# A change to a kernel

A Trainium2 kernel in Tile for eight cores. Each change is traced through the code before it is run; then its result is given, and at the end why.

## The inputs

From the reference program:

~~~python
kernel_name = 'mk_conv_seq_d1_conv_nhwc768_1b4fcf'
_drawn_inputs = setup_float32
def setup_float32(seed: int = 0):
    np.random.seed(seed)
    _w = jnp.asarray
    def _rec_inputs():
        import jax
        import jax.numpy as jnp
        _gk = jax.random.key(0)
        x = -4.65e-05 + 0.9999 * jax.random.normal(jax.random.fold_in(_gk, 1), (4, 128, 128, 768), jnp.float32)
        return x
    x = _rec_inputs()
    def _L0_conv_setup():
        import jax, jax.numpy as jnp
        import numpy as np
        HIDDEN = 768
        NUM_BLOCKS = 8
        BLOCK = HIDDEN // NUM_BLOCKS
        FACTOR = 1
        LAMBDA = 0.01
        SCALE = 0.02
        def _softshrink(v, lam):
            return jnp.sign(v) * jnp.maximum(jnp.abs(v) - lam, 0.0)
        key = jax.random.key(0)
        k0, k1, k2, k3, k4 = jax.random.split(key, 5)
        B, H, W, C = (4, 128, 128, HIDDEN)
        x = jax.random.normal(k0, (B, H, W, C), dtype=jnp.float32)
        w1 = SCALE * jax.random.normal(k1, (2, NUM_BLOCKS, BLOCK, BLOCK * FACTOR), dtype=jnp.float32)
        b1 = SCALE * jax.random.normal(k2, (2, NUM_BLOCKS, BLOCK * FACTOR), dtype=jnp.float32)
        w2 = SCALE * jax.random.normal(k3, (2, NUM_BLOCKS, BLOCK * FACTOR, BLOCK), dtype=jnp.float32)
        b2 = SCALE * jax.random.normal(k4, (2, NUM_BLOCKS, BLOCK), dtype=jnp.float32)
        return {'x': x, 'w1': w1, 'b1': b1, 'w2': w2, 'b2': b2}
    _L0_conv_all = _L0_conv_setup()
    _L0_conv_in = {k: v for k, v in _L0_conv_all.items() if k in ('w1', 'b1', 'w2', 'b2', )}
    del _L0_conv_all
    return {
        "x": x,
        "L0_conv_w1": _L0_conv_in["w1"],
        "L0_conv_b1": _L0_conv_in["b1"],
        "L0_conv_w2": _L0_conv_in["w2"],
        "L0_conv_b2": _L0_conv_in["b2"],
    }
def setup_float32(seed=0):
    import zlib
    import numpy as np
    out = dict(_drawn_inputs(seed))
    spreads = {}
    factors = {'L0_conv_b1': 8.0}
    for name, (base, spread) in spreads.items():
        noise = np.random.default_rng([zlib.crc32(name.encode()), seed]).standard_normal(out[name].shape)
        drawn = base * np.exp(spread * noise) if base else spread * noise
        out[name] = jnp.asarray(drawn.astype(out[name].dtype))
    for name, factor in factors.items():
        out[name] = (out[name] * factor).astype(out[name].dtype)
    return out
def setup_inputs():
    return {k: jnp.asarray(v).astype(jnp.bfloat16) for k, v in setup_float32(0).items()}
~~~

## The kernel

This version passes the check below.

~~~python
import numpy as np
import ml_dtypes
import concourse.bass as bass
from concourse import mybir
from concourse.replica_groups import get_cc_xor_peer_info
BF = mybir.dt.bfloat16
F32 = mybir.dt.float32
ALU = mybir.AluOpType
ACTF = mybir.ActivationFunctionType
POOL = mybir.EngineType.Pool
SP = mybir.EngineType.SP
PE = mybir.EngineType.PE
ACT = mybir.EngineType.Activation
DVE = mybir.EngineType.DVE
N = 128
C = 96
CH = 768
LAM = 0.01
NB = 4
def input_shard_spec():
    blk = ("core_a", "core_b", "hbm")
    return {
        "L0_conv_w1": (None, blk, None, None),
        "L0_conv_b1": (None, blk, None),
        "L0_conv_w2": (None, blk, None, None),
        "L0_conv_b2": (None, blk, None),
    }
def _tables():
    th = 2 * np.pi / N
    s = 1 / np.sqrt(N)
    k = np.arange(N)
    kw = np.arange(65)
    ho = np.arange(1, 64)
    a = th * np.outer(k, kw)
    fwe = np.stack([np.cos(a), -np.sin(a)], -1).reshape(N, 130) * s
    fwo = np.stack([-np.sin(a), -np.cos(a)], -1).reshape(N, 130) * s
    rc = np.concatenate([np.cos(th * np.outer(kw, k)), np.sin(th * np.outer(ho, k))], 0) * s
    rc[0] *= 0.5
    rc[64] *= 0.5
    r5 = np.concatenate([np.cos(th * np.outer(k, kw)), np.sin(th * np.outer(k, ho))], 1) * s
    a2 = th * np.outer(np.arange(64), k)
    sg = (-1.0) ** k
    fe = np.stack([2 * np.cos(a2), -2 * np.sin(a2)], 1) * s
    fo = np.stack([2 * np.sin(a2), 2 * np.cos(a2)], 1) * s
    fe[0, 0], fe[0, 1] = s, sg * s
    fo[0, 0], fo[0, 1] = -sg * s, s
    eye = np.eye(N)
    flip = eye[(-k) % N]
    parts = {
        "fwe": fwe, "fwo": fwo, "rc": rc, "r5": r5,
        "fe": fe.reshape(N, N), "fo": fo.reshape(N, N),
        "me": (eye + flip) / 2, "md": (eye - flip) / 2, "mdn": -(eye - flip) / 2,
        "ih": eye / 2, "ihn": -eye / 2,
    }
    offs, o = {}, 0
    for n, v in parts.items():
        offs[n] = (o, o + v.shape[1])
        o += v.shape[1]
    return np.concatenate(list(parts.values()), 1).astype(ml_dtypes.bfloat16), offs
def kernel(tc, ins, outs):
    nc = tc.nc
    x, out = ins["x"], outs[0]
    tab, offs = _tables()
    xw = x.rearrange("b h w c -> b w h c")
    ow = out.rearrange("b h w c -> b w h c")
    with (
        tc.sbuf_pool(name="const", bufs=1) as cpool,
        tc.sbuf_pool(name="big", bufs=1) as big,
        tc.sbuf_pool(name="gs", bufs=3) as gsp,
        tc.sbuf_pool(name="sh", bufs=2) as shp,
        tc.sbuf_pool(name="qs", bufs=2) as qsp,
        tc.psum_pool(name="ps", bufs=8) as pp,
    ):
        ct = cpool.tile([N, tab.shape[1]], BF, name="ct")
        hi = np.float32(ml_dtypes.bfloat16(-LAM))
        lamt = np.repeat([[hi], [-LAM - hi]], 192, 1).astype(ml_dtypes.bfloat16)
        ind = np.zeros((1, N, 130), ml_dtypes.bfloat16)
        ind[0, 0] = 1
        tabd = nc.inline_tensor(tab, name="dft_tables")
        T = {n: ct[:, a:b] for n, (a, b) in offs.items()}
        wm = cpool.tile([C + 1, 2, 192], BF, name="wm")
        w4r = cpool.tile([C + 3, 192], BF, name="w4r")
        w4i = cpool.tile([C, 192], BF, name="w4i")
        xfs = [big.tile([N, N, C], BF, name=f"xf{i}") for i in range(2)]
        a1 = big.tile([C + 1, N, 130], BF, name="a1")
        nc.gpsimd.dma_start(out=a1[C:C + 1], in_=nc.inline_tensor(ind, name="row0_mask")[:, :, :])
        osp = big.tile([N, N, C], BF, name="osp")
        eo = big.tile([N, C, N], BF, name="eo")
        spec = big.tile([N, 384], BF, name="spec")
        o1s = [big.tile([C + 3, 2, 2, N], BF, name=f"o1_{i}") for i in range(3)]
        for t in o1s:
            nc.gpsimd.memset(t[C:C + 3], 1.0)
        rts = [big.tile([N, 17, C], BF, name=f"rt{i}") for i in range(4)]
        hx = big.tile([N, 17, C], BF, name="hx")
        stages = [big.tile([N, 8, CH], BF, name=f"stage{i}") for i in range(NB)]
        busy = {"A": 0.0, "V": 0.0}
        def evac(dst, src, n):
            if busy["A"] + n / 1.2 + 52 <= busy["V"] + n / 0.96 + 65:
                busy["A"] += n / 1.2 + 52
                nc.scalar.copy(dst, src)
            else:
                busy["V"] += n / 0.96 + 65
                nc.vector.tensor_copy(dst, src)
        def keep_warm(n):
            ps = pp.tile([N, 512], F32, name="ps")
            for _ in range(n):
                nc.tensor.matmul(ps[:, 0:260], lhsT=ct[:, 0:N], rhs=ct[:, 0:260], start=True, stop=True)
        raws = {}
        folded = []
        off = {e: e.partition_id() * C for e in (nc.sync,)}
        def rows(e, u, a, b, c=None):
            return xw[u, :, a:b, bass.ds(off[e], C) if c is None else slice(c, c + C)]
        def span(q):
            lo = 8 * q + 1
            return [(0, lo, lo + 8), (8, 121 - lo, 129 - lo)] + ([(16, 0, 1)] if q == 7 else [])
        segs = [(8 * q + 1, 8) for q in range(7)] + [(57, 4), (61, 4)]
        def fetch0(q):
            lo, k = segs[q]
            n = 3 if q == 8 else k
            if q == 8:
                nc.sync.dma_start(out=osp[:, 0:1, :], in_=rows(nc.sync, 0, 0, 1))
            nc.sync.dma_start(out=osp[:, lo:lo + k, :], in_=rows(nc.sync, 0, lo, lo + k))
            nc.sync.dma_start(out=osp[:, 129 - lo - n:129 - lo, :], in_=rows(nc.sync, 0, 129 - lo - n, 129 - lo))
        def fold0(q):
            lo, k = segs[q]
            n = 3 if q == 8 else k
            xf = xfs[0]
            ra, rv = osp[:, lo:lo + k, :], osp[:, 128 - lo:128 - lo - k:-1, :]
            nc.vector.tensor_add(xf[:, lo:lo + k, :], ra, rv)
            nc.vector.tensor_sub(xf[:, 64 + lo:64 + lo + n, :], ra[:, 0:n], rv[:, 0:n])
            if q == 8:
                nc.gpsimd.tensor_add(xf[:, 0:1, :], osp[:, 0:1, :], osp[:, 0:1, :])
            busy["V"] += 110 * k
        def fetch(u, q):
            rt = rts[q % 4]
            if u == 1:
                for p, h, e in span(q):
                    nc.sync.dma_start(out=rt[:, p:p + e - h, :], in_=rows(nc.sync, u, h, e))
            raws[u, q] = rt[:, 0:8, :], rt[:, 15:7:-1, :], rt[:, 16:17, :]
        def fold(u, q):
            xf = xfs[u % 2]
            lo = 8 * q + 1
            n = 7 if q == 7 else 8
            ra, rv, r0 = raws.pop((u, q))
            ds = []
            ds.append((nc.gpsimd if u == 1 else nc.vector).tensor_add(xf[:, lo:lo + 8, :], ra, rv))
            ds.append(nc.gpsimd.tensor_sub(xf[:, 64 + lo:64 + lo + n, :], ra[:, 0:n], rv[:, 0:n]))
            if q == 7:
                ds.append(nc.gpsimd.tensor_add(xf[:, 0:1, :], r0, r0))
            folded.extend(ds)
            if u > 1:
                busy["V"] += 450
        def s1(u, q):
            xf = xfs[u % 2]
            lo, k = segs[q] if u == 0 else (8 * q + 1, 8)
            end = lo + k == 65
            ev = list(range(lo, lo + k))
            od = list(range(64 + lo, 64 + lo + k - end))
            groups = [lst[g:g + 3] for lst in (ev, od) for g in range(0, len(lst), 3)] + ([[0]] if end else [])
            for g in groups:
                ps = pp.tile([N, 512], F32, name="ps")
                for i, r in enumerate(g):
                    fw = T["fwe"] if r < 65 else T["fwo"]
                    nc.tensor.matmul(ps[0:C, i * 130:(i + 1) * 130], lhsT=xf[:, r, :], rhs=fw, start=True, stop=True)
                m = len(g)
                evac(a1[0:C, g[0]:g[0] + m, :], ps[0:C, 0:m * 130].rearrange("p (a b) -> p a b", a=m), m * 130)
                yield 67 * m
        def mix(kws, gs):
            m = len(kws)
            ps = pp.tile([N, 512], F32, name="ps")
            for i, kw in enumerate(kws):
                o = ps[:, i * 192:(i + 1) * 192]
                nc.tensor.matmul(o, lhsT=a1[:, :, 2 * kw], rhs=wm[:, 0, :], start=True, stop=False)
                nc.tensor.matmul(o, lhsT=a1[0:C, :, 2 * kw + 1], rhs=wm[0:C, 1, :], start=False, stop=True)
            evac(gs[:, 0:m * 192], ps[:, 0:m * 192], m * 192)
        def hdft(m, gs, o1):
            ps = pp.tile([N, 512], F32, name="ps")
            for ri in range(2):
                for i in range(m):
                    nc.tensor.matmul(ps[0:C, (ri * m + i) * N:(ri * m + i + 1) * N],
                                     lhsT=gs[:, i * 192 + ri * C:i * 192 + (ri + 1) * C], rhs=T["rc"],
                                     start=True, stop=True)
            busy["A"] += m * 213 + 52
            nc.scalar.activation(o1[0:C, :, 0:m, :], ps[0:C, 0:2 * m * N].rearrange("p (r a b) -> p r a b", r=2, a=m),
                                 ACTF.Relu)
        def mlp(m, o1):
            ps = pp.tile([N, 512], F32, name="ps")
            for i in range(m):
                o = ps[:, i * 192:(i + 1) * 192]
                nc.tensor.matmul(o, lhsT=o1[:, 0, i, :], rhs=w4r[:], start=True, stop=False)
                nc.tensor.matmul(o, lhsT=o1[0:C, 1, i, :], rhs=w4i[:], start=False, stop=True)
            sh = shp.tile([N, 384], BF, name="sh")
            busy["A"] += m * 160 + 52
            nc.scalar.activation(sh[:, 0:m * 192], ps[:, 0:m * 192], ACTF.Relu)
            return ps, sh
        def shrink(m, dst, ps, sh):
            busy["V"] += m * 200 + 65
            nc.vector.scalar_tensor_tensor(dst, ps[:, 0:m * 192], 2 * LAM, sh[:, 0:m * 192], op0=ALU.add, op1=ALU.min)
        def loop(u):
            todo = [(0, 64)] + [(k, k + 1) for k in range(1, 63, 2)] + [(63,)]
            n = len(todo)
            of = osp[:].rearrange("p s c -> p (s c)")
            gst, o1t, vt = {}, {}, {}
            for i in range(n + 5):
                if 0 <= i - 5:
                    kws = todo[i - 5]
                    dst = spec[:] if i == 5 else of[:, 2 * kws[0] * C:2 * (kws[0] + len(kws)) * C]
                    shrink(len(kws), dst, *vt.pop(i - 5))
                if i == 8:
                    special()
                if i < n:
                    gst[i] = gsp.tile([N, 384], BF, name="gs")
                    mix(todo[i], gst[i])
                if 0 <= i - 2 < n:
                    o1t[i - 2] = o1s[(u * n + i) % 3]
                    hdft(len(todo[i - 2]), gst.pop(i - 2), o1t[i - 2])
                if 0 <= i - 4 < n:
                    vt[i - 4] = mlp(len(todo[i - 4]), o1t.pop(i - 4))
                yield 1050 if 4 <= i < n else 700
        def special():
            ps = pp.tile([N, 512], F32, name="ps")
            r0, i0, r6, i6 = (spec[:, j * C:(j + 1) * C] for j in range(4))
            nc.tensor.matmul(ps[:, 0:C], lhsT=T["me"], rhs=r0, start=True, stop=False)
            nc.tensor.matmul(ps[:, 0:C], lhsT=T["mdn"], rhs=i6, start=False, stop=True)
            nc.tensor.matmul(ps[:, C:2 * C], lhsT=T["md"], rhs=i0, start=True, stop=False)
            nc.tensor.matmul(ps[:, C:2 * C], lhsT=T["me"], rhs=r6, start=False, stop=True)
            evac(osp[:, 0:2, :], ps[:, 0:2 * C].rearrange("p (a b) -> p a b", a=2), 192)
        def s5(u):
            busy["A"] = busy["V"] = max(busy.values())
            for g in range(0, C, 4):
                ps = pp.tile([N, 512], F32, name="ps")
                for i in range(4):
                    nc.tensor.matmul(ps[:, i * N:(i + 1) * N], lhsT=osp[:, :, g + i], rhs=T["r5"], start=True, stop=True)
                for a in ((0, 2) if g >= C - 8 else (0,)):
                    k = 2 if g >= C - 8 else 4
                    evac(eo[:, g + a:g + a + k, :], ps[:, a * N:(a + k) * N].rearrange("p (a b) -> p a b", a=k), k * N)
                yield
        def s6(u, j):
            xf = xfs[u % 2]
            st = stages[(u * 16 + j) % NB]
            last = j == 15
            h0 = 4 * j + 1
            nq = 3 if last else 4
            eoh = eo[:].rearrange("p c s -> p s c")
            def half(fm, im, col, row, n):
                ps = pp.tile([N, 512], F32, name="ps")
                nc.tensor.matmul(ps[:, 0:n * C], lhsT=T[fm], rhs=eoh[:, col:col + n, :], start=True, stop=False)
                nc.tensor.matmul(ps[:, 0:n * C], lhsT=T[im], rhs=xf[:, row:row + n, :], start=False, stop=True)
                return ps
            P = half("fe", "ih", h0, h0, 4)
            Q = half("fo", "ihn", 64 + h0, 64 + h0, nq)
            busy["A"] += 372
            busy["V"] += 930
            pv = P[:, 0:4 * C].rearrange("p (a b) -> p a b", a=4)
            qs = qsp.tile([N, 4, C], F32, name="qs")
            nc.scalar.copy(qs[:, 0:nq, :], Q[:, 0:nq * C].rearrange("p (a b) -> p a b", a=nq))
            qv = qs[:, 0:nq, :]
            nc.vector.tensor_sub(st[:, 0:nq, 0:C], pv[:, 0:nq], qv)
            if last:
                nc.scalar.copy(st[:, 3:4, 0:C], pv[:, 3:4])
                nc.vector.tensor_add(st[:, 6:3:-1, 0:C], pv[:, 0:nq], qv)
                Z = half("fe", "ih", 0, 0, 1)
                nc.scalar.copy(st[:, 7:8, 0:C], Z[:, 0:C].unsqueeze(1))
            else:
                nc.vector.tensor_add(st[:, 7:3:-1, 0:C], pv, qv)
        with tc.collective(replica_groups=[list(range(8))], shared_outs=[s[:] for s in stages + rts], sems=2 * NB + 4) as cc:
            arr, crd, axs = cc.sems[:NB], cc.sems[NB:2 * NB], cc.sems[2 * NB:]
            pieces = [(u, q) for u in (2, 3) for q in range(8)]
            helper = {p: 1 + k % 7 for k, p in enumerate(pieces)}
            load_at, push_at, take_at, fold_at = {}, {}, {}, {}
            for u, q in pieces:
                i0 = 16 * (u - 2)
                load_at.setdefault(i0 + 2 * q, []).append((u, q))
                push_at.setdefault(i0 + max(4, 2 * q + 2), []).append((u, q))
                take_at.setdefault(i0 + max(4, 2 * q + 2) + 2, []).append((u, q))
                fold_at.setdefault(i0 + max(6, 2 * q + 5), []).append((u, q))
            stores = {}
            def send(u, j):
                i = u * 16 + j
                b = i % NB
                st = stages[b]
                h0 = 4 * j + 1
                for arm in tc.SwitchCoreId([POOL, SP], n=128):
                    r = arm.logical % 8
                    if r:
                        p = get_cc_xor_peer_info(arm.logical, r)
                        for v, q in load_at.get(i, ()):
                            for a, h, e in span(q):
                                nc.sync.dma_start(out=rts[q % 4][:, a:a + e - h, :], in_=rows(nc.sync, v, h, e, r * C))
                            if helper[v, q] == r:
                                for a, h, e in span(q):
                                    nc.sync.dma_start(out=hx[:, a:a + e - h, :], in_=rows(nc.sync, v, h, e, 0))
                        if i >= NB:
                            cc.wait_inc(crd[b], 1, block_collective=True)
                        cc.remote_dma_fused([bass.RemoteDMATransfer(
                            dma_engine_mask=p.peer_dma_mask,
                            pieces=[([st[:, q, 0:C]],
                                     [bass.Dst(st[:, q, r * C:(r + 1) * C], rid=p.peer_routing_id, pnc=p.peer_pid,
                                               write_sem=arr[b].sem)]) for q in range(8)])])
                        for v, q in push_at.get(i, ()):
                            if helper[v, q] == r:
                                m = 17 if q == 7 else 16
                                cc.remote_dma_fused([bass.RemoteDMATransfer(
                                    dma_engine_mask=p.peer_dma_mask,
                                    pieces=[([hx[:, 0:m, :]], [bass.Dst(rts[q % 4][:, 0:m, :], rid=p.peer_routing_id,
                                                                        pnc=p.peer_pid, write_sem=axs[q % 4].sem)])])])
                    else:
                        cc.wait_entry_barrier(synchronizes=[st[:]])
                        tot = sum(bin(get_cc_xor_peer_info(arm.logical + q, q).peer_dma_mask).count("1")
                                  for q in range(1, 8))
                        cc.wait_inc(arr[b], tot, acquire=[st[:]])
                        if j == 15:
                            stores.setdefault((i, arm.logical), []).append(nc.sync.dma_start(out=ow[u, :, 61:68, :], in_=st[:, 0:7, :]))
                            stores.setdefault((i, arm.logical), []).append(nc.sync.dma_start(out=ow[u, :, 0:1, :], in_=st[:, 7:8, :]))
                        else:
                            stores.setdefault((i, arm.logical), []).append(nc.sync.dma_start(out=ow[u, :, h0:h0 + 4, :], in_=st[:, 0:4, :]))
                            stores.setdefault((i, arm.logical), []).append(nc.sync.dma_start(out=ow[u, :, 125 - h0:129 - h0, :], in_=st[:, 4:8, :]))
                        for v, q in take_at.get(i, ()):
                            k = helper[v, q]
                            m = get_cc_xor_peer_info(arm.logical + k, k).peer_dma_mask
                            cc.wait_inc(axs[q % 4], bin(m).count("1"), acquire=[rts[q % 4][:]])
            def credit(i):
                if i < 0 or i + NB >= 64:
                    return
                b = i % NB
                for arm in tc.SwitchCoreId([POOL], n=128):
                    if arm.logical % 8 == 0:
                        ps = [get_cc_xor_peer_info(arm.logical, q) for q in range(1, 8)]
                        used, ts = 0, []
                        for p in sorted(ps, key=lambda p: bin(p.peer_dma_mask).count("1")):
                            m = p.peer_dma_mask & ~used
                            m &= -m
                            used |= m
                            ts.append(bass.RemoteDMATransfer(dma_engine_mask=m, dsts=[bass.Dst(
                                None, rid=p.peer_routing_id, pnc=p.peer_pid, write_sem=crd[b].sem)]))
                        sig = cc.remote_dma_fused(ts)
                        for d in stores[i, arm.logical] + folded:
                            tc.add_manual_dep(sig.ins, d.ins.name, mybir.DependencyInfo(
                                mybir.DependencyClass.Sync, mybir.DependencyReason.DATA), reason="stage chunk stored")
                folded.clear()
            def first(u):
                for q in range(8):
                    yield from s1(u, q)
                yield from loop(u)
            def main():
                for q in range(9):
                    fetch0(q)
                nc.sync.dma_start(out=ct[:, 260:], in_=tabd[:, 260:])
                fold0(0)
                for q in range(9):
                    if q < 8:
                        fold0(q + 1)
                    run(s1(0, q))
                    keep_warm(4 if q < 6 else 2 if q < 8 else 6)
                at = (2, 3, 4, 5, 12, 16, 20, 24)
                ahead = first(1)
                for k, _ in enumerate(loop(0)):
                    if k >= 33:
                        keep_warm((2, 3, 4, 5, 9)[k - 33])
                    for q in range(8):
                        if k == at[q]:
                            fetch(1, q)
                        if k == at[q] + 7:
                            fold(1, q)
                run(s5(0))
                for u in range(4):
                    total, done = (0, 0) if u == 3 else (128 * 67 + 33 * 1050 + 4 * 700, 0)
                    g = (ahead if u == 0 else first(u + 1)) if u < 3 else iter(())
                    for j in range(16):
                        s6(u, j)
                        send(u, j)
                        credit(u * 16 + j - 2)
                        while done < total * j / 14 and not (u and j < 4 and done > 67 * (96 if j < 2 else 112)):
                            d = next(g, None)
                            if d is None:
                                break
                            done += d
                        for v, q in fold_at.get(u * 16 + j, ()):
                            fetch(v, q)
                            fold(v, q)
                    for _ in g:
                        pass
                    if u < 3:
                        run(s5(u + 1))
            def run(g):
                for _ in g:
                    pass
            nc.scalar.preload_act_table(ACTF.Relu)
            nc.scalar.dma_start(out=ct[:, 0:260], in_=tabd[:, 0:260])
            w1, w2 = ins["L0_conv_w1"], ins["L0_conv_w2"]
            b1, b2 = ins["L0_conv_b1"], ins["L0_conv_b2"]
            for p in range(2):
                nc.gpsimd.dma_start(out=wm[0:C, 0, p * C:(p + 1) * C], in_=w1[p, 0])
                nc.gpsimd.dma_start(out=wm[C:C + 1, 0, p * C:(p + 1) * C], in_=b1[p])
                nc.gpsimd.dma_start(out=w4r[0:C, p * C:(p + 1) * C], in_=w2[p, 0])
                nc.gpsimd.dma_start(out=w4r[C:C + 1, p * C:(p + 1) * C], in_=b2[p])
            nc.gpsimd.tensor_copy(wm[0:C, 1, C:], wm[0:C, 0, 0:C])
            nc.gpsimd.tensor_scalar_mul(wm[0:C, 1, 0:C], wm[0:C, 0, C:], -1.0)
            nc.gpsimd.tensor_copy(w4i[:, C:], w4r[0:C, 0:C])
            nc.gpsimd.tensor_scalar_mul(w4i[:, 0:C], w4r[0:C, C:], -1.0)
            nc.gpsimd.tensor_scalar_mul(wm[C:C + 1, 0, :], wm[C:C + 1, 0, :], 2 * N ** 0.5)
            nc.gpsimd.dma_start(out=w4r[C + 1:C + 3, :], in_=nc.inline_tensor(lamt, name="lam_rows")[:, :])
            with tc.manual_schedule(engines={PE, ACT, DVE}):
                main()
~~~

## The check

Each version is built for the chip and then run in the instruction-level simulator with its race detector on. The run must end, and the outputs must be finite and agree with the reference within bounds. A version can fail by a data race, a semaphore race, a deadlock, NaN or inf, wrong values, a read of memory that it has not written, or a refusal by the build. The simulator fills memory that was never written with NaN and refuses most reads of bytes that still belong to an earlier tile. Tile gives a tile its slot at its first write; tiles of one tag take their slots in the order in which the code first writes them, while other ready work may be reordered; a deadlock over slots is found when the kernel is built.

## Change 1, to the kernel above

~~~diff
--- before.py
+++ after.py
@@ -292,18 +292,15 @@
                                     nc.sync.dma_start(out=hx[:, a:a + e - h, :], in_=rows(nc.sync, v, h, e, 0))
                         if i >= NB:
                             cc.wait_inc(crd[b], 1, block_collective=True)
-                        cc.remote_dma_fused([bass.RemoteDMATransfer(
-                            dma_engine_mask=p.peer_dma_mask,
-                            pieces=[([st[:, q, 0:C]],
-                                     [bass.Dst(st[:, q, r * C:(r + 1) * C], rid=p.peer_routing_id, pnc=p.peer_pid,
-                                               write_sem=arr[b].sem)]) for q in range(8)])])
+                        pieces = [([st[:, q, 0:C]],
+                                   [bass.Dst(st[:, q, r * C:(r + 1) * C], rid=p.peer_routing_id, pnc=p.peer_pid,
+                                             write_sem=arr[b].sem)]) for q in range(8)]
                         for v, q in push_at.get(i, ()):
                             if helper[v, q] == r:
                                 m = 17 if q == 7 else 16
-                                cc.remote_dma_fused([bass.RemoteDMATransfer(
-                                    dma_engine_mask=p.peer_dma_mask,
-                                    pieces=[([hx[:, 0:m, :]], [bass.Dst(rts[q % 4][:, 0:m, :], rid=p.peer_routing_id,
-                                                                        pnc=p.peer_pid, write_sem=axs[q % 4].sem)])])])
+                                pieces.append(([hx[:, 0:m, :]], [bass.Dst(rts[q % 4][:, 0:m, :], rid=p.peer_routing_id,
+                                                                          pnc=p.peer_pid, write_sem=axs[q % 4].sem)]))
+                        cc.remote_dma_fused([bass.RemoteDMATransfer(dma_engine_mask=p.peer_dma_mask, pieces=pieces)])
                     else:
                         cc.wait_entry_barrier(synchronizes=[st[:]])
                         tot = sum(bin(get_cc_xor_peer_info(arm.logical + q, q).peer_dma_mask).count("1")
@@ -315,29 +312,28 @@
                         else:
                             stores.setdefault((i, arm.logical), []).append(nc.sync.dma_start(out=ow[u, :, h0:h0 + 4, :], in_=st[:, 0:4, :]))
                             stores.setdefault((i, arm.logical), []).append(nc.sync.dma_start(out=ow[u, :, 125 - h0:129 - h0, :], in_=st[:, 4:8, :]))
+                        credit(i - 2, arm)
                         for v, q in take_at.get(i, ()):
                             k = helper[v, q]
                             m = get_cc_xor_peer_info(arm.logical + k, k).peer_dma_mask
                             cc.wait_inc(axs[q % 4], bin(m).count("1"), acquire=[rts[q % 4][:]])
-            def credit(i):
+                folded.clear()
+            def credit(i, arm):
                 if i < 0 or i + NB >= 64:
                     return
                 b = i % NB
-                for arm in tc.SwitchCoreId([POOL], n=128):
-                    if arm.logical % 8 == 0:
-                        ps = [get_cc_xor_peer_info(arm.logical, q) for q in range(1, 8)]
-                        used, ts = 0, []
-                        for p in sorted(ps, key=lambda p: bin(p.peer_dma_mask).count("1")):
-                            m = p.peer_dma_mask & ~used
-                            m &= -m
-                            used |= m
-                            ts.append(bass.RemoteDMATransfer(dma_engine_mask=m, dsts=[bass.Dst(
-                                None, rid=p.peer_routing_id, pnc=p.peer_pid, write_sem=crd[b].sem)]))
-                        sig = cc.remote_dma_fused(ts)
-                        for d in stores[i, arm.logical] + folded:
-                            tc.add_manual_dep(sig.ins, d.ins.name, mybir.DependencyInfo(
-                                mybir.DependencyClass.Sync, mybir.DependencyReason.DATA), reason="stage chunk stored")
-                folded.clear()
+                ps = [get_cc_xor_peer_info(arm.logical, q) for q in range(1, 8)]
+                used, ts = 0, []
+                for p in sorted(ps, key=lambda p: bin(p.peer_dma_mask).count("1")):
+                    m = p.peer_dma_mask & ~used
+                    m &= -m
+                    used |= m
+                    ts.append(bass.RemoteDMATransfer(dma_engine_mask=m, dsts=[bass.Dst(
+                        None, rid=p.peer_routing_id, pnc=p.peer_pid, write_sem=crd[b].sem)]))
+                sig = cc.remote_dma_fused(ts)
+                for d in stores[i, arm.logical] + folded:
+                    tc.add_manual_dep(sig.ins, d.ins.name, mybir.DependencyInfo(
+                        mybir.DependencyClass.Sync, mybir.DependencyReason.DATA), reason="stage chunk stored")
             def first(u):
                 for q in range(8):
                     yield from s1(u, q)
@@ -356,7 +352,7 @@
                 ahead = first(1)
                 for k, _ in enumerate(loop(0)):
                     if k >= 33:
-                        keep_warm((2, 3, 4, 5, 9)[k - 33])
+                        keep_warm((2, 3, 4, 5, 3)[k - 33])
                     for q in range(8):
                         if k == at[q]:
                             fetch(1, q)
@@ -369,7 +365,6 @@
                     for j in range(16):
                         s6(u, j)
                         send(u, j)
-                        credit(u * 16 + j - 2)
                         while done < total * j / 14 and not (u and j < 4 and done > 67 * (96 if j < 2 else 112)):
                             d = next(g, None)
                             if d is None:
~~~

### Trace

**Step 1. The hunks in order.**
- Hunk 1, push side (`r != 0`): the stage push and the helper push of `hx` become one `remote_dma_fused` with 8 or 9 pieces. It touches `st`, `hx`, the peer's `stages` and `rts`, and `arr[b]` and `axs[q % 4]`.
- Hunk 2, receive side (`r == 0`): `credit(i - 2, arm)` now runs inside the `[POOL, SP]` switch, after the stores and before the `axs` waits.
- Hunk 2, second part: `folded.clear()` moves from the end of `credit` to the end of `send`. The `SwitchCoreId([POOL])` of `credit` goes.
- Hunk 3: the last `keep_warm` count goes from 9 to 3.
- Hunk 4: the call of `credit` after `send` goes.

**Step 2. Can one helper have two pieces to append in one trip?** `helper = 1 + k % 7`. At i=4 both (2,0) and (2,1) are pushed, by helpers 1 and 2. At i=20 (3,0) and (3,1) have k=8 and 9, so helpers 2 and 3. Every other push trip within one batch has one piece. At i=16, (2,7) alone is pushed (k=7, helper 1). The list is therefore 8 or 9 long.

Is `hx` loaded before it is sent? Piece k=0 is loaded at i=0 and sent at i=4; k=7 is loaded at i=14 and sent at 16. Those loads are `nc.sync.dma_start(out=hx...)` in the same program, and the fused send names `hx[:, 0:m, :]` as a source, so Tile sees the read after write. Helper 1 next loads k=14, (3,6), at i=28, after the send of k=7. Nothing overlaps.

**Step 3. Do the counts still fit?** The receiver expects `tot`, the sum of popcounts of the seven masks, although each old transfer had eight pieces naming `arr[b].sem`. So increments were one per engine per transfer, not per piece. The new transfer names two semaphores, and the receiver expects popcount on `axs` as well. Whether the builder writes each distinct semaphore once per engine, or insists on one semaphore per transfer, is decided inside `remote_dma_fused`, which is not printed. The printed lines show a per-`Dst` `write_sem`, which is consistent with two. This stays a residual risk, not a finding.

**Step 4. Does the credit's new place make a cycle?** In `send(2)` core 0 waits `arr[2]`, issues stores of chunk 2, then credits chunk 0, which needs only `stores[0]`. Peers push chunk 2 without any credit, as `i >= NB` is false. In `send(4)` core 0 waits for chunk 4; peers need credit 0, sent in `send(2)`. In `send(6)` the credit for 4 precedes the wait on `axs[0]`; the push of (2,0) was at i=4. At the end, `send(61)` calls `credit(59)`, 59+4=63, issued; `send(62)` returns early with 60. Chunk 63 waits for credit 59. No cycle follows.

`stores[i, arm.logical]` for chunk i-2 was filled two sends earlier under the same key, so the lookup holds. The 16 arms with `logical % 8 == 0` all use `folded` before the clear, which stands after the arm loop.

**Step 5. What does a credit protect?** It frees stage b, and through `+ folded` it also frees `rts`: a helper's write into core 0's `rts[q % 4]` follows `cc.wait_inc(crd[b], ...)` only. For steady state take fold (2,0): it is emitted after `send(6)`. `credit(5)`, called in `send(7)`, depends on it. The next write of `rts[0]` is the push of (2,4) at i=10, after the helper's wait at i=9 for credit 5. Ordered. For (2,7): folded after `send(19)`, named by `credit(18)` in `send(20)`; `rts[3]` is next written by (3,3) at i=24, after the wait at 22. Ordered.

**Step 6. And the first trips?** `folded` holds the operations of `fold(1, 0)` to `fold(1, 7)`, appended during `loop(0)` at k = 9 to 31, before any `send`. In the old code `credit(-2)` and `credit(-1)` returned at `if i < 0` before reaching `folded.clear()`. The list lived until `credit(0)`, which took all of it as Sync dependencies.

In the new code `send(0)` calls `credit(-2, arm)`, which returns, and then `send` runs `folded.clear()`. At `send(2)`, `credit(0, arm)` finds an empty list. The folds of image 1 are named by no credit at all.

**Step 7. Which accesses lose their order?** On core 0 `fold(1, 4)` reads `rts[0]` and `fold(1, 5)` reads `rts[1]`. The helpers for (2,0) and (2,1) write `rts[0]` and `rts[1]` at i=4, after credit 0. `rts[2]` (fold (1,6)) is written at i=6 and `rts[3]` (fold (1,7)) at i=8.

**Step 8. Is there another path from those folds to credit 0?**
- SP: `fetch(1, 7)` reuses `rts[3]` and so waits for `fold(1, 3)`; the stores come later on SP. That covers folds 0 to 3, not 4 to 7.
- PE and DVE: `s1(1, q)` reads `xfs[1]`. With `total` about 46026, the advance after j=1 stops near 3287, about 49 rows, within q=0 to q=3. It reaches no row of fold (1,4) before `send(2)`. `s6(0, 0..2)` reads `xfs[0]` only.
- The `arr` wait and `wait_entry_barrier(synchronizes=[st[:]])` speak of the stage.
- So program order may put them first, but POOL is not in `manual_schedule`, so the scheduler may order it. The Trainium skill's GPSIMD page says consecutive Pool instructions are no barrier between the Q7 cores: completion gates only what waits on the instruction's semaphore.

So Pool issue order does not establish that all partitions of `rts[0]` have been read when the credit leaves. The dependency that supplied that wait was in `folded`, now cleared.

**Step 9. Remaining place.** `keep_warm(3)` takes one `ps` slot as with 9; its matmuls are unread. Closed.

**Step 10. Weighing.** The dropped dependency stands on every schedule: the remote write of `rts[0]` at i=4 against core 0's Pool reads in `fold(1, 4)`, ordered by nothing but issue on one queue. In time the folds lie far ahead, so values would likely be right; a race detector should object first. What could spare it is a detector that counts Pool issue order as completion. The two-semaphore transfer is the second risk. The forecast is a data race on `rts`.

Verdict before the run: it fails with a data race (chance of passing: 33 in 100).

### Result

The version failed with a data race.

~~~text
concourse.bass_interp.WorkerRaceCondition: Worker process crashed during simulation: 1 (exit code 1)
Worker 1 raised bass_rust.RaceCondition: Multi-core race on rt1_130: prior op issued by core 0, current op issued by core 2 (detected on core 0)
WRITE(rt1_130) without proper synchronization with prior op READ(rt1_130) which is core 0 Pool instruction #36, but this WRITE is only synchronized with core 0 Pool instructions through #32.
Prior Instruction I-961 :  PL TensorTensor out=[dt.bfloat16@xf1_117_set+10080:[[12288, 128], [1, 768]]] in=[dt.bfloat16@rt1_130_set:[[1632, 128], [1, 768]], dt.bfloat16@rt1_130_set+1440:[[1632, 128], [-96, 8], [1, 96]]] op=AluOpType.subtract  update:S[Pool_88]++1 layer=timed_kernel
Current Instruction I-2937 :  PL RemoteDMAHostgenTriggerAnt wait:S[monotonic_255]>=R[Pool_monotonic_255_cnt] out=[dt.bfloat16@stage0_134_set+192:[[6144, 128], [1, 96]], dt.bfloat16@stage0_134_set+960:[[6144, 128], [1, 96]], dt.bfloat16@stage0_134_set+1728:[[6144, 128], [1, 96]], dt.bfloat16@stage0_134_set+2496:[[6144, 128], [1, 96]], dt.bfloat16@stage0_134_set+3264:[[6144, 128], [1, 96]], dt.bfloat16@stage0_134_set+4032:[[6144, 128], [1, 96]], dt.bfloat16@stage0_134_set+4800:[[6144, 128], [1, 96]], dt.bfloat16@stage0_134_set+5568:[[6144, 128], [1, 96]], dt.bfloat16@rt1_130_set:[[1632, 128], [1 [cut]
~~~

## Trying a fix

Steps 6 to 8 found this. I-961 is core 0's Pool #36, the subtract of `fold(1, 5)` reading `rt1`; core 2's I-2937 pushes (2,1), ordered only through #32. The list must survive until `credit(0)`, so the clear waits for `i >= 2`.

~~~diff
--- before.py
+++ after.py
@@ -318,5 +318,6 @@
                             m = get_cc_xor_peer_info(arm.logical + k, k).peer_dma_mask
                             cc.wait_inc(axs[q % 4], bin(m).count("1"), acquire=[rts[q % 4][:]])
-                folded.clear()
+                if i >= 2:
+                    folded.clear()
             def credit(i, arm):
                 if i < 0 or i + NB >= 64:
~~~

Sends 0 and 1 now keep the folds of image 1, and every core-0 arm of `send(2)` names them before the clear. Later folds are still named by the credit of the next send. Sends 62 and 63 clear without a credit, but no push follows them. The risk left is the fused transfer: whether both `arr` and `axs` gain one count per engine, which the first race may have hidden. That weighs less than the closed gap. Chance of passing: 80 in 100.

The patched version passed the check.

The run confirms the repair: the race is gone, and the merged push with its two semaphores met every count; no chip run was made. The patch cures the fault, gives up no part of the change and orders no more than the old kernel did. The forecast's "no push follows them" is false: `send(63)` pushes chunk 63 after the clear in `send(62)`. What holds is that no credit follows. The `keep_warm` cut was not tested alone.

## Why change 1 failed

The rule that decides is the one that step 8 takes from the Trainium skill's GPSIMD page: issue order on Pool does not show that a read has finished. Before the change, the clear stood in `credit` behind `if i < 0 or i + NB >= 64`, so early calls kept the list. On a chip the values would probably still be right, since the credit also awaits chunk 0's stores (not run).

The trace in hindsight. Step 4 is loose in one premise: it has core 0 wait for `arr[2]` and sets the credit for 4 before a wait on `axs[0]`, but here `cc.wait_inc` without `block_collective=True` itself holds no engine; later accesses of its `acquire=` buffers wait for the count. Its conclusion does not depend on this, and the patched version bears it out. Steps 6, 7 and 8 decided the case and hold. Step 10 put `rts[0]` and `fold(1, 4)` first; the reported pair is the next one that step 7 lists.

Step 3 rested on the unseen inside of `remote_dma_fused`. The patched version keeps one push with two semaphores and passes, so the builder accepts that form and the counts hold in the simulator. On step 10's doubt, whether the detector would take Pool issue order for completion, the message counts core 0's Pool only through #32. It does not print the credit's place on the Pool queue; if the fold was issued first, issue order was not taken for completion.

To carry over. When a shared dependency list's clear moves out of a function with early returns, run the first trips and check that no read which a later remote write must follow is cleared before a signal that this write waits for has named it, unless another path orders the two.
